# A change to a kernel

A Trainium2 kernel in raw Bass. Each change is traced through the code before it is run; then its result is given, and at the end why.

## The inputs

The reference program's inputs, by name, type and shape:

~~~text
x: float32 [8, 256, 128]
ctx_1024: float32 [8, 256, 128]
mask_BxSxS2_bf1: bool [8, 256, 256]
L0_attn_mem: float32 [64, 128]
L0_attn_wq: float32 [128, 128]
L0_attn_wk: float32 [128, 128]
L0_attn_wv: float32 [128, 128]
L0_attn_wo: float32 [128, 128]
L0_attn_w1: float32 [512, 128]
L0_attn_b1: float32 [512]
L0_attn_w2: float32 [128, 512]
L0_attn_b2: float32 [128]
L0_attn_lin1: float32 [128, 128]
L0_attn_lin2: float32 [128, 128]
L0_attn_alpha: float32 []
L0_attn_theta: float32 []
L0_xattn_wq: float32 [128, 128]
L0_xattn_bq: float32 [128]
L0_xattn_wk: float32 [128, 128]
L0_xattn_bk: float32 [128]
L0_xattn_wv: float32 [128, 128]
L0_xattn_bv: float32 [128]
L0_xattn_wo: float32 [128, 128]
L0_xattn_bo: float32 [128]
L0_ffn_router_w: float32 [8, 128]
L0_ffn_w1: float32 [8, 128, 512]
L0_ffn_w2: float32 [8, 512, 128]
L1_attn_W_Q: float32 [128, 128]
L1_attn_W_K: float32 [128, 128]
L1_attn_W_V: float32 [128, 128]
L1_xattn_igate_w: float32 [8, 384]
L1_xattn_igate_b: float32 [8]
L1_xattn_fgate_w: float32 [8, 384]
L1_xattn_fgate_b: float32 [8]
L1_xattn_out_w: float32 [128]
L1_ffn_gate_w: float32 [8, 128]
L1_ffn_gate_b: float32 [8]
L1_ffn_expert_w: float32 [8, 128, 128]
L1_ffn_expert_b: float32 [8, 128]
~~~

## The kernel

This version passes the check below. Parts that the changes do not touch are left out, as marked.

~~~python
from contextlib import ExitStack
import concourse.bass as bass
from concourse import mybir
F32 = mybir.dt.float32
BF16 = mybir.dt.bfloat16
U8 = mybir.dt.uint8
U32 = mybir.dt.uint32
ALU = mybir.AluOpType
ACT = mybir.ActivationFunctionType
AX = mybir.AxisListType
P = 128
B, S, D = 8, 256, 128
NB = 2
STEPS = B // NB
T = NB * S
# ... lines 16 to 23 left out
KB = P + WIN
# ... lines 25 to 33 left out
H2, DH2 = 8, 16
# ... lines 35 to 38 left out
TERMS = [(0, 0), (0, 1), (0, 2), (1, 0), (1, 1), (2, 0)]
class Signal:
    def __init__(self, sem, per=1, primed=0, extra=0):
        self.sem, self.per, self.primed, self.extra = sem, per, primed, extra
    def count(self, step):
        return self.per + (self.extra if is_first(step) else 0)
    def at(self, step, n=None):
        n = self.count(step) if n is None else n
        return self.sem, self.before(step)[1] + n
# ... lines 48 to 56 left out
class Chain:
    def __init__(self, eng, links, step):
        self.eng, self.links, self.step, self.n = eng, links, step, 0
    def link(self, ins, apart=None):
        self.n += 1
        ins.then_inc(self.links.sem, 1)
        if apart:
            wait_apart(self.eng, apart, *self.links.at(self.step, self.n))
        else:
            self.eng.wait_ge(*self.links.at(self.step, self.n))
    def mark(self, ins):
        self.n += 1
        ins.then_inc(self.links.sem, 1)
        return self.n
    def wait(self, n):
        self.eng.wait_ge(*self.links.at(self.step, n))
    def close(self):
        assert self.n == self.links.count(self.step), (self.links.sem, self.n)
def decoder_kernel(nc, a, out, parts_dram):
    with ExitStack() as ctx:
        def sb(name, shape, dt=F32, scope=ctx):
            return scope.enter_context(nc.sbuf_tensor(name, shape, dt))
        def signal(name, per=1, primed=0, extra=0):
            return Signal(ctx.enter_context(nc.semaphore(name)), per, primed, extra)
        bank = [ctx.enter_context(nc.psum_tensor(f"bank{i}", [P, 512], F32)) for i in range(8)]
# ... lines 82 to 145 left out
        NU = NB * QC
        MU_C = NB * H2
# ... lines 148 to 153 left out
        pTb_copied = signal("pTb_copied", NU, extra=1)
# ... lines 155 to 171 left out
        upd_pe = signal("upd_pe")
# ... lines 173 to 185 left out
        ctxT = sb("ctxT", [P, T], scope=stacks)
        def counted_on(old, per):
            return Signal(old.sem, per, primed=old.before(STEPS)[1])
        b_x_loaded = signal("b_x_loaded", 32)
        ctxT_loaded = signal("ctxT_loaded", 16)
        masks_loaded = signal("masks_loaded", 32)
# ... lines 192 to 196 left out
        lin1 = signal("lin1")
        lin_ready = signal("lin_ready")
        g_ready = signal("g_ready", 2)
        merged = signal("merged")
        merged_tr = signal("merged_tr")
# ... lines 202 to 210 left out
        kf_ready = signal("kf_ready")
# ... lines 212 to 214 left out
        k_saved = signal("k_saved", 16)
        q_saved = [signal(f"q_saved{j}", 16) for j in range(3)]
# ... lines 217 to 242 left out
        xt_m = counted_on(scores_a, NB)
# ... lines 244 to 249 left out
        slots_ready = counted_on(max_a, 1)
        x_twice = counted_on(exp_a, 1)
        scattered = signal("scattered", 16 * PAIRS)
        rows_loaded = [signal(f"rows_loaded{j}", 16) for j in range(2)]
        rows_tr = counted_on(norm_a, 2)
        rowsT_ready = counted_on(pT_a, 2)
        up_ready = signal("up_ready", 2 * FC)
        he_ready = signal("he_ready", 2 * FC)
        down_ready = signal("down_ready", 2)
        rows_out = counted_on(pTa_copied, 2)
# ... lines 260 to 267 stand in the diff
        rstd_1 = counted_on(mx_tr, 4)
        norm_1 = counted_on(neg_max_ready, 2 * NC)
        x_tr_1 = counted_on(sT_ready, 2)
        xt_1 = counted_on(exp_ready, 2)
        q_c = counted_on(pv_ready, 1)
        k_c = counted_on(o_copied, 1)
        v_c = counted_on(o_tr, 1)
# ... lines 275 to 279 left out
        var_5 = counted_on(o_tok_ready, 1)
        rstd_5 = counted_on(s_ready, 2)
        norm_5 = counted_on(r_scored, NC)
# ... lines 283 to 299 left out
        cs_ready = counted_on(ranks, MU_C)
        v2_ready = signal("v2_ready")
        MU = NB * H2
        DEEP = 3
        eu_ready = counted_on(k_copied, MU)
        decay_made = counted_on(v_copied, MU)
        decay_ready = signal("decay_ready", MU)
        c_ready = signal("c_ready", MU)
# ... lines 308 to 312 left out
        pooled_ready = counted_on(qk_ready, 1)
        rep_ready = counted_on(v_ready, 1)
        fl_ready = counted_on(q_copied, 1)
        fmax_ready = counted_on(oT_copied, 1)
        fe_ready = counted_on(vT_copied, 1)
        f_units = [(2 * cc + c, half) for cc in range(NC // 2) for half in range(2) for c in range(2)]
        FU = len(f_units)
        f_ready = signal("f_ready", FU)
        f_act = signal("f_act", FU)
        f_added = signal("f_added", FU // 2)
        out_saved = signal("out_saved", 16)
# ... lines 324 to 329 stand in the diff
        pool_c = counted_on(pred_a, 1)
        scope_a = ExitStack()
        xin = sb("xin", [P, NB, KW], scope=scope_a)
        xtok = sb("xtok", [P, NC + 1, P], scope=scope_a)
# ... lines 334 to 355 left out
        stage.close()
# ... lines 357 to 412 left out
        stage.close()
        stage = ExitStack()
        fb_row = sb("fb_row", [1, 1, E * P], scope=stage)
        fb_m = sb("fb_m", [1, E * P], BF16, scope=stage)
        stage.close()
# ... lines 418 to 424 stand in the diff
        Y = sb("Y", [P, NC, P], scope=scope_c)
        R = sb("R", [P, NC, P], scope=scope_c)
        mix_sum = sb("mix_sum", [P, NC, P], scope=scope_c)
        pair_rows = sb("pair_rows", [P, PAIRS, P], scope=scope_c)
        spot_i = sb("spot_i", [P, PAIRS], U32, scope=scope_c)
        pair_gate = sb("pair_gate", [P, PAIRS], scope=scope_c)
        bn = sb("bn", [P, NC, 6], scope=scope_c)
        mv = sb("mv", [P, NC, 2], scope=scope_c)
        log_var = sb("log_var", [P, NC], scope=scope_c)
        rstd = sb("rstd", [P, NC], scope=scope_c)
        bn_2 = sb("bn_2", [P, NC, 6], scope=scope_c)
        mv_2 = sb("mv_2", [P, NC, 2], scope=scope_c)
        log_var_2 = sb("log_var_2", [P, NC], scope=scope_c)
        rstd_2 = sb("rstd_2", [P, NC], scope=scope_c)
        c_ctxT = sb("c_ctxT", [P, T], scope=scope_c)
        ctx_tok = sb("ctx_tok", [P, NC, P], scope=scope_c)
        o5 = sb("o5", [P, NB, 2, S], scope=scope_c)
        o_tok = sb("o_tok", [P, NC, P], scope=scope_c)
        pooled_rep = sb("pooled_rep", [P, NB, P], scope=scope_c)
        fl = sb("fl", [P, NB, E], scope=scope_c)
        ftop = sb("ftop", [P, NB, 8], scope=scope_c)
        fe = sb("fe", [P, NB, E], scope=scope_c)
        fs = sb("fs", [P, 2, NB], scope=scope_c)
        fgate = sb("fgate", [P, NB, E], scope=scope_c)
# ... lines 449 to 453 left out
        stage.close()
# ... lines 455 to 461 left out
        gi, gf, gl, cs, ga, pm, gm = (hT[0:NB * H2, k, half * S:(half + 1) * S] for k in range(FC) for half in range(2) if (k, half) != (FC - 1, 1))
        pb2 = sb("pb2", [NB * H2, S], BF16, scope=stage)
        a_col = sb("a_col", [P, 2, NC, H2], scope=stage)
        em_col = sb("em_col", [P, 2, NC, H2], scope=stage)
        decay = sb("decay", [P, DEEP, S + P], scope=stage)
        cT = sb("cT", [P, 2, 4, S + P], scope=stage)
        den = sb("den", [P, NC, H2], scope=stage)
        hh = o_tok[:].rearrange("p c (h d) -> p c h d", d=DH2)
        hm = sb("hm", [P, 2, NC * H2], scope=stage)
        hrs = sb("hrs", [P, NC * H2], scope=stage)
        gl_act = cT[:].rearrange("p g j s -> p (g j s)")[:, 0:2048].rearrange("p (n f) -> p n f", n=4)
# ... lines 473 to 478 stand in the diff
        def chunks(i):
            return NC + (1 if is_first(i) else 0)
        def s_banks(u):
# ... lines 482 to 489 left out
        def c_bank(n):
            return bank[6 + n % 2]
# ... lines 492 to 531 left out
        def _(sp):
            for dst, src in first_w:
                sp.dma_start(dst, src).then_inc(first_loaded.sem, 16)
            def load_xin(i):
                sp.dma_start(xin[:, :, M:KW], a["xT"][:, bass.ds(i * T, T)].rearrange("d (b t) -> d b t", b=NB)).then_inc(xin_loaded.sem, 16)
            def load_xtok(i):
                sp.dma_start(xtok[:, 0:NC, :], a["x"].rearrange("b s d -> (b s) d")[bass.ds(i * T, T), :].rearrange("(c p) d -> p c d", p=P)).then_inc(xtok_loaded.sem, 16)
            load_xin(0)
            for dst, src in loads_w:
                sp.dma_start(dst, src).then_inc(load_w.sem, 16)
            load_xtok(0)
            sp.wait_ge(*sums_zero.at(0))
            for dst, src in late_w:
                sp.dma_start(dst, src).then_inc(late_loaded.sem, 16)
# ... lines 546 to 553 left out
            def load_x(i):
                rows_of = bass.ds(i * T, T)
                sp.dma_start(xT_in[:], a["xT"][:, rows_of]).then_inc(b_x_loaded.sem, 16)
                sp.dma_start(x_in[:], a["x"].rearrange("b s d -> (b s) d")[rows_of, :].rearrange("(c p) d -> p c d", p=P)).then_inc(b_x_loaded.sem, 16)
            def load_masks(i):
                rows_of = bass.ds(i * T, T)
                sp.dma_start(mask_q[:], a["mask_BxSxS2_bf1"].rearrange("b q k -> (b q) k")[rows_of, :].rearrange("(c p) k -> p c k", p=P)).then_inc(masks_loaded.sem, 16)
                sp.dma_start(mask_k[:], a["maskT"].rearrange("b k q -> (b k) q")[rows_of, :].rearrange("(c p) q -> p c q", p=P)).then_inc(masks_loaded.sem, 16)
            def load_ctxT(i):
                sp.dma_start(ctxT[:], a["ctxT"][:, bass.ds(i * T, T)]).then_inc(ctxT_loaded.sem, 16)
            def save_k(i):
                sp.wait_ge(*k_parts_ready.at(i))
                sp.dma_start(parts_dram[0].rearrange("j d t -> d j t"), k_parts[:]).then_inc(k_saved.sem, 16)
            def save_q(i):
                for j in range(3):
                    sp.wait_ge(*q_parts_ready.at(i, j + 1))
                    sp.dma_start(parts_dram[1, j], q_parts[:, j, :]).then_inc(q_saved[j].sem, 16)
            def stack_k(i):
                sp.wait_ge(*k_saved.at(i))
                for s in range(2):
                    for r, (_, part) in enumerate(TERMS):
                        lo = (2 * r + s) * DH1
                        sp.dma_start(k_stack[lo:lo + DH1, :, s, :], of_heads(0, part)[DH1 * s:DH1 * (s + 1)]).then_inc(k_stacked.sem, 16)
            def stack_q(i):
                for j in range(3):
                    sp.wait_ge(*q_saved[j].at(i))
                    for r in [r for r, term in enumerate(TERMS) if term[0] == j]:
# ... lines 581 to 605 left out
            sp.wait_ge(*x_twice.at(STEPS - 1))
            def load_rows(e):
                sp.dma_start(rows[0:ROWS, e % 2], expert_in[e * SLOTS:(e + 1) * SLOTS].rearrange("(t p) d -> p t d", p=ROWS)).then_inc(rows_loaded[e % 2].sem, 16)
            for e in range(2):
                load_rows(e)
            def load_ctx(i):
# ... lines 612 to 632 stand in the diff
                if i + 1 < STEPS:
                    sp.wait_ge(*pre_ready.at(i))
                    load_ctx(i + 1)
                    sp.wait_ge(*v2_ready.at(i))
                    load_ctx_tok(i + 1)
# ... lines 638 to 646 stand in the diff
        @block.gpsimd
        def _(pool):
            def select(made, tile, op, fill, base, pattern, channel):
                made.link(pool.affine_select(out=tile, in_=tile, compare_op=op, fill=fill, base=base,
                                             pattern=pattern, channel_multiplier=channel))
            made = Chain(pool, zeros_made, 0)
# ... lines 653 to 661 left out
            made.close()
# ... lines 663 to 675 left out
            made = Chain(pool, masks_made, 0)
# ... lines 677 to 686 left out
            made.close()
# ... lines 688 to 690 left out
            def split_k(i):
                pool.wait_ge(*kh_ready.at(i))
                pool_chain = Chain(pool, pool_b, i)
                pool_chain.link(pool.tensor_tensor(kr[:], kf[:], k_parts[:, 0, :], ALU.subtract), passed)
                pool_chain.link(pool.tensor_copy(k_parts[:, 1, :], kr[:]))
                pool.tensor_tensor(k_parts[:, 2, :], kr[:], k_parts[:, 1, :], ALU.subtract).then_inc(k_parts_ready.sem, 1)
                pool_chain.close()
            def masks(i):
                wait_apart(pool, passed, *masks_loaded.at(i))
                pool.tensor_scalar(add_q[:], mask_q[:], -1.0, -NEG, ALU.add, ALU.mult)
                pool.tensor_scalar(add_k[:], mask_k[:], -1.0, -NEG, ALU.add, ALU.mult).then_inc(masks_ready.sem, 1)
            def mix(i, following):
# ... lines 703 to 707 left out
                pool.tensor_tensor(vT_all[:, bass.ds(i * T, T)], Xm[:].rearrange("p c d -> p (c d)"), Xm[:].rearrange("p c d -> p (c d)"), ALU.add).then_inc(x_twice.sem, 1)
# ... lines 709 to 711 left out
                for n in range(PAIRS):
                    pool.indirect_dma_start(expert_in, bass.IndirectOffsetOnAxis(slot_i[:, n:n + 1], 0), Xm[:, n % NC, :], None).then_inc(scattered.sem, 16)
            split_k(0)
            masks(0)
            residual(0)
            pool.wait_ge(*slots_zero.at(0))
            with pool.Fori(0, STEPS - 1) as i:
# ... lines 719 to 725 stand in the diff
            def gather(i):
                wait_apart(pool, passed, *spots_ready.at(i))
                for b in range(NB):
                    for n in [j * NC + b * QC + c for j in range(2) for c in range(QC)]:
                        pool.indirect_dma_start(pair_rows[:, n, :], None, expert_out, bass.IndirectOffsetOnAxis(spot_i[:, n:n + 1], 0)).then_inc(gathered[b].sem, 16)
            def context_values(i):
# ... lines 732 to 734 left out
                pool.tensor_scalar(v2_aug[:, :, :, 0:DH2], ctx_tok[:].rearrange("p c (h d) -> p c h d", h=H2), float(DH2) ** -0.5, None, ALU.mult).then_inc(v2_ready.sem, 1)
# ... lines 736 to 755 left out
        def _(pe):
# ... lines 757 to 762 left out
            def swa_and_gradients(i):
# ... lines 764 to 788 left out
                def transposes(u):
# ... lines 790 to 792 left out
                    else:
                        pe.wait_ge(*pTa_copied.at(i, u))
                        pe.wait_ge(*pTb_copied.at(i, u))
# ... lines 796 to 804 left out
                def outputs(u):
                    b, c = units[u]
                    s = u % 2
                    pe.wait_ge(*pTb_copied.at(i, u + 1))
# ... lines 809 to 914 left out
            last.then_inc(upd_pe.sem, 1)
            def head(i, n):
                if n < FC:
                    if n == 0:
                        pe.wait_ge(*b_x_loaded.at(i))
                        pe.wait_ge(*kf_ready.at(i))
# ... lines 921 to 923 left out
                if n == 4:
                    pe.wait_ge(*hT_b.at(i))
                    pe.matmul(bank[1][:], w["L0_attn_lin1T"][:], vT_all[:, bass.ds(i * T, T)], start=True, stop=True).then_inc(lin1.sem, 1)
                if n == 5:
                    pe.wait_ge(*g_ready.at(i, 1))
# ... lines 929 to 934 left out
                if n == 7:
                    pe.wait_ge(*merged.at(i))
                    for c in range(NC):
                        last = pe.transpose(bank[1][:, c * P:(c + 1) * P], g1[:, c * P:(c + 1) * P], ident[:])
                    last.then_inc(merged_tr.sem, 1)
# ... lines 940 to 947 left out
            def keys(i):
                pe.wait_ge(*ctxT_loaded.at(i))
                pe.matmul(bank[1][:], w["L0_xattn_wkT"][:], ctxT[:], start=True, stop=True).then_inc(k_b.sem, 1)
# ... lines 951 to 1070 left out
            def experts():
# ... lines 1072 to 1091 left out
                def down(e):
                    pe.wait_ge(*he_ready.at(e))
                    for part in range(2):
                        if e > 0:
                            pe.wait_ge(*rows_out.at(e - 1, part + 1))
# ... lines 1097 to 1110 left out
            def first(i, n):
                par = i % 2
# ... lines 1113 to 1120 left out
                if n == 1:
# ... lines 1122 to 1124 left out
                    pe.matmul(bank[1][:], w["L1_attn_W_Q"][:], XT[:, par, :], start=True, stop=True).then_inc(q_c.sem, 1)
                    pe.matmul(bank[0][:], w["L1_attn_W_K"][:], XT[:, par, :], start=True, stop=True).then_inc(k_c.sem, 1)
# ... lines 1127 to 1159 left out
                if n == 6:
                    for c in range(NC):
                        pe.wait_ge(*norm_1.at(i, NC + c + 1))
                        last = pe.transpose(bank[0][:, c * P:(c + 1) * P], X[:, par, c, :], ident[:])
# ... lines 1164 to 1174 left out
            def gate_products(i, j):
                for b in range(NB):
                    src = XT[:, i % 2, b * S:(b + 1) * S] if j == 0 else c_ctxT[:, b * S:(b + 1) * S]
                    last = pe.matmul(bank[1][0:32 + NB * H2, 0:S], gates_w[:, b, j, :], src,
                                     start=(j == 1 and b == 0), stop=(j == 0 and b == NB - 1))
                return last
            def second(i, following):
                par = i % 2
                def decays(n):
                    if n >= 2:
                        pe.wait_ge(*decay_made.at(i, n - 1))
                    pe.matmul(e_bank(n)[:, 0:S], head_sel[:, n, :], neg_pm[:, par, :], start=True, stop=True).then_inc(eu_ready.sem, 1)
                def context_scores(n):
                    b, h = n // H2, n % H2
# ... lines 1189 to 1196 stand in the diff
                    pe.wait_ge(*c_ready.at(i, 4 * n + 4))
                    for c, lo, q0, width in ((0, 0, 0, S), (1, S, P, P)):
                        for j in range(4):
                            last = pe.matmul(bank[2 + b][32 * j:32 * j + 32, g * S + q0:g * S + q0 + width],
                                             v2_aug[:, b * QC + c, 4 * g + j, :], cT[:, g, j, lo:lo + width],
# ... lines 1202 to 1206 left out
                        for g in range(2):
                            last = pe.transpose(bank[2 + b][:, (c * 2 + g) * P:(c * 2 + g + 1) * P], o5[:, b, g, c * P:(c + 1) * P], ident[:])
                    last.then_inc(o5_tr.sem, 1)
# ... lines 1210 to 1218 stand in the diff
                    context_scores(n)
                    if n >= 5 and n % 4 == 1:
                        mixed(n // 4 - 1)
# ... lines 1222 to 1230 left out
                for b in range(NB):
                    for c in range(QC):
                        pe.wait_ge(*norm_4.at(i, b * QC + c + 1))
                        last = pe.transpose(bank[2 + b][:, c * P:(c + 1) * P], X[:, par, b * QC + c, :], ident[:])
                    last.then_inc(x_tr_4.sem, 1)
                for b in range(NB):
                    for c in range(QC):
                        last = pe.matmul(bank[7][:, b * P:(b + 1) * P], X[:, par, b * QC + c, :], ones[:], start=(c == 0), stop=(c == QC - 1))
                last.then_inc(pooled_ready.sem, 1)
                pe.wait_ge(*fb_ready.at(0))
                for n, (c, half) in enumerate(f_units):
# ... lines 1242 to 1269 left out
        def _(act):
            act.wait_ge(*mem_qk.at(0))
            act.copy(qT_mem[:], bank[1][:, 0:M]).then_inc(mem_q_done.sem, 1)
            def swa_and_gradients(i):
                nu = chunks(i)
                act.wait_ge(*qk_ready.at(i))
                act.copy(qT[:], bank[5][:]).then_inc(q_copied.sem, 1)
                for h in range(2, H0):
                    r = slice(DH0 * h, DH0 * h + DH0)
                    act.copy(kpad[r, h, :, M:KW], bank[6][r].rearrange("p (b t) -> p b t", b=NB)).then_inc(k_copied_too.sem, 1)
                act.wait_ge(*v_ready.at(i))
                for b in range(NB):
                    for j, n in enumerate([P, P, M]):
                        act.copy(vtok[0:n, b, j, :], v_banks[b][0:n, j * P:(j + 1) * P]).then_inc(v_copied.sem, 1)
# ... lines 1284 to 1301 left out
                for u, (b, c) in enumerate(units[:nu]):
# ... lines 1303 to 1309 left out
                    else:
                        act.copy(probsT_a[:, s], bank[3][:]).then_inc(pTa_copied.sem, 1)
# ... lines 1312 to 1320 left out
                act.copy(oT[:, 0:T], bank[7][:]).then_inc(oT_copied.sem, 1)
                if is_first(i):
                    act.copy(oT[:, T:T + M], bank[1][:, 0:M]).then_inc(oT_copied.sem, 1)
# ... lines 1324 to 1333 left out
                if is_first(i):
                    act.wait_ge(*swa_ready.at(i))
                    act.copy(vT_mem[:], bank[2][:, 0:M]).then_inc(vT_copied.sem, 1)
                act.wait_ge(*eT_tr.at(i))
                act.copy(etok[:, 0:NC, :], bank[7][:].rearrange("p (c d) -> p c d", c=NC)).then_inc(etok_copied.sem, 1)
                if is_first(i):
                    act.copy(etok[0:M, NC, :], bank[1][0:M, 0:P]).then_inc(etok_copied.sem, 1)
# ... lines 1341 to 1351 left out
            def head(i, n):
# ... lines 1353 to 1355 left out
                if n == 4:
                    act.wait_ge(*k_parts_ready.at(i))
                    act.wait_ge(*lin1.at(i))
                    act.activation(g1[:], bank[1][:], ACT.Tanh, scale=0.5).then_inc(g_ready.sem, 1)
                if n == 6:
                    act.wait_ge(*lin_ready.at(i))
                    act.activation(g2[:], bank[1][:], ACT.Tanh, scale=0.5).then_inc(g_ready.sem, 1)
# ... lines 1363 to 1368 left out
                if n == 8:
                    act.wait_ge(*x_tr_h.at(i))
                    act.copy(XT1[:], bank[1][:]).then_inc(xt_h.sem, 1)
            def keys(i):
                act.wait_ge(*k_b.at(i))
                act.activation(kf[:], bank[1][:], ACT.Identity, bias=x_bk[:, 0:1]).then_inc(kf_ready.sem, 1)
                act.wait_ge(*kf_ready.at(i))
                act.copy(k_parts[:, 0, :], kf[:]).then_inc(kh_ready.sem, 1)
# ... lines 1377 to 1384 left out
            def mix(i, following):
                def copy_outputs(b, half):
# ... lines 1387 to 1389 left out
                    act.copy(o_heads[:, 2 * half:2 * half + 2, :], bank[0][:].rearrange("p (g q) -> p g q", g=2)).then_inc(o_copied.sem, 1)
# ... lines 1391 to 1408 left out
                act.copy(o_T[:], bank[0][:]).then_inc(o_T_ready.sem, 1)
                roots(mv_m, log_var_m, recip_m, var_m, rstd_m, lambda s, n: s.at(i, n))
                for b in range(NB):
                    act.wait_ge(*x_tr_m.at(i, b + 1))
                    act.copy(XTm[:, b * S:(b + 1) * S], bank[7 - b][:, 0:S]).then_inc(xt_m.sem, 1)
# ... lines 1414 to 1428 left out
            def first(i, n):
                par = i % 2
                if n == 0:
                    root(mv, log_var, rstd, var_1, rstd_1, i, 0)
                if n == 1:
                    act.wait_ge(*x_tr_1.at(i, 1))
                    act.copy(XT[:, par, :], bank[0][:]).then_inc(xt_1.sem, 1)
                if n == 2:
                    act.wait_ge(*q_c.at(i))
                    act.copy(aq[:], bank[1][:]).then_inc(aq_ready.sem, 1)
                if n == 3:
                    act.wait_ge(*v_c.at(i))
                    act.copy(av[:], bank[1][:].rearrange("p (c d) -> p c d", c=NC)).then_inc(aq_ready.sem, 1)
# ... lines 1442 to 1450 left out
                if n == 5:
                    for b in range(NB):
                        act.wait_ge(*apT_ready.at(i, b + 1))
                        act.copy(apT[:, b, :], bank[b][:, 0:3 * P]).then_inc(apT_copied.sem, 1)
                if n == 6:
                    root(mv, log_var, rstd, var_1, rstd_1, i, 1)
# ... lines 1457 to 1463 stand in the diff
                    act.activation(gl[:], cs[:], ACT.Ln, bias=1.0).then_inc(ln_ready.sem, 1)
                if n == 9:
                    act.wait_ge(*cols_ready.at(i))
                    act.copy(a_col[:, par].rearrange("p (b c) h -> p c b h", b=NB), cols[:, 0]).then_inc(a_col_ready.sem, 1)
            cols = bank[0][:, 0:2 * NC * H2].rearrange("p (n c b h) -> p n c b h", n=2, c=QC, b=NB)
            def second(i, following):
                par = i % 2
                def copy_mixed(b):
                    act.wait_ge(*pv2_ready.at(i, 2 * b + 2))
                    act.copy(o5[:, b], bank[2 + b][:].rearrange("p (g q) -> p g q", g=2)).then_inc(o5_copied.sem, 1)
                if i > 0:
                    act.preload_act_table_set(LOG_EXP)
                act.activation(em_col[:, par].rearrange("p (b c) h -> p c b h", b=NB), cols[:, 1], ACT.Exp, scale=-1.0).then_inc(em_col_ready.sem, 1)
                act.wait_ge(*a_col_ready.at(i))
                for n in range(MU):
                    b, h = n // H2, n % H2
                    act.wait_ge(*eu_ready.at(i, n + 1))
                    if n >= DEEP:
                        act.wait_ge(*c_ready.at(i, n - DEEP + 1))
                    act.activation(decay[:, n % DEEP, 0:S], e_bank(n)[:, 0:S], ACT.Exp, bias=a_col[:, par, b * QC, h:h + 1])
                    act.activation(decay[:, n % DEEP, S:S + P], e_bank(n)[:, P:S], ACT.Exp, bias=a_col[:, par, b * QC + 1, h:h + 1]).then_inc(decay_made.sem, 1)
# ... lines 1485 to 1494 left out
                act.activation(hm[:, 1, :], hm[:, 0, :], ACT.Ln, bias=eps[:, 0:1], scale=1.0 / DH2).then_inc(rstd2_ready.sem, 1)
# ... lines 1496 to 1500 left out
                for b in range(NB):
                    act.wait_ge(*x_tr_4.at(i, b + 1))
                    act.copy(XT[:, par, b * S:(b + 1) * S], bank[2 + b][:, 0:S]).then_inc(xt_4.sem, 1)
# ... lines 1504 to 1531 left out
        def _(dve):
# ... lines 1533 to 1543 left out
            def swa_and_gradients(i):
# ... lines 1545 to 1550 left out
                def maxima(u):
# ... lines 1552 to 1557 left out
                    for h in range(H0):
                        src = s_banks(u)[h // 2][0:n, (h % 2) * KB:(h % 2) * KB + keys]
# ... lines 1560 to 1572 left out
                for u, (b, c) in enumerate(units[:nu]):
                    s = u % 2
                    dve.wait_ge(*pT_a.at(i, u + 1))
                    if c is None:
                        dve.memset(probsT_b[:, s, 0:1], 0.0).then_inc(pTb_copied.sem, 1)
                    else:
                        dve.tensor_copy(probsT_b[:, s], bank[4][0:WIN]).then_inc(pTb_copied.sem, 1)
# ... lines 1580 to 1584 left out
                dve.tensor_copy(vT_all[:, bass.ds(i * T, T)], bank[0][:]).then_inc(vT_copied.sem, 1)
# ... lines 1586 to 1621 left out
            for n, (new, old, grad, step_of) in enumerate(pairs):
                if n == 2:
                    dve.wait_ge(*upd_pe.at(0))
# ... lines 1625 to 1633 left out
            dve.tensor_tensor(fb_parts[64:65, :], fb_row[:, 0], fb_m[:], ALU.subtract).then_inc(fb_ready.sem, 1)
            def statistics(chain, x, st, m, ready, parts=NB, done=None):
                part = [range(p * NC // parts, (p + 1) * NC // parts) for p in range(parts)]
# ... lines 1637 to 1648 left out
            def head(i, n, chain):
                if n == 4:
                    dve.wait_ge(*g_ready.at(i, 1))
# ... lines 1652 to 1655 left out
                if n == 6:
                    dve.wait_ge(*g_ready.at(i))
                    chain.link(dve.scalar_tensor_tensor(g2[:], g2[:], 1.0, memT[:], ALU.add, ALU.mult))
                    dve.tensor_tensor(g1[:], g1[:], g2[:], ALU.add).then_inc(merged.sem, 1)
                if n == 7:
                    dve.wait_ge(*merged_tr.at(i))
# ... lines 1662 to 1664 left out
                if n == 8:
                    dve.wait_ge(*rstd_h.at(i))
                    for c in range(NC):
                        dve.tensor_scalar(X1[:, c, :], R1[:, c, :], mv_h[:, c, 0:1], recip_h[:, c:c + 1], ALU.subtract, ALU.mult).then_inc(x_norm_h.sem, 1)
                if n == 9:
# ... lines 1670 to 1676 left out
                    dve.tensor_tensor(q_parts[:, 2, :], qr[:], q_parts[:, 1, :], ALU.subtract).then_inc(q_parts_ready.sem, 1)
# ... lines 1678 to 1683 left out
            def mix(i, following):
# ... lines 1685 to 1687 left out
                def negated(m):
# ... lines 1689 to 1696 left out
                    dve.tensor_tensor(dst[64:72], neg_r[:], neg_m[:], ALU.subtract).then_inc(neg_max_ready.sem, 1)
# ... lines 1698 to 1733 left out
                dve.wait_ge(*x_twice.before(i))
                for b in range(NB):
                    dve.wait_ge(*rstd_m.at(i, 2 * (b + 1)))
                    for c in range(b * QC, (b + 1) * QC):
                        dve.tensor_scalar(Xm[:, c, :], Rm[:, c, :], mv_m[:, c, 0:1], recip_m[:, c:c + 1], ALU.subtract, ALU.mult).then_inc(x_norm_m.sem, 1)
# ... lines 1739 to 1745 left out
                dve.tensor_tensor(share[:, 0, :], top[:, :, 1], top[:, :, 0], ALU.subtract).then_inc(share_diff.sem, 1)
# ... lines 1747 to 1765 left out
                dve.tensor_copy(spots_all[:, bass.ds(i * PAIRS, PAIRS)], spot)
                chain.link(dve.tensor_tensor(slot_f[:], spot, trash[:], ALU.subtract))
# ... lines 1768 to 1774 left out
                dve.tensor_tensor(gates_all[:, bass.ds(i * PAIRS, PAIRS)], share[:, 2:4, :].rearrange("p j c -> p (j c)"), kept, ALU.mult)
                chain.close()
            def experts():
# ... lines 1778 to 1783 left out
                def rows_of(e):
                    for part in range(2):
                        dve.wait_ge(*down_ready.at(e, part + 1))
                        if e >= 2:
# ... lines 1788 to 1797 stand in the diff
            def first(i, n, chain):
                par = i % 2
                if n == 0:
                    chain.link(dve.tensor_copy(pair_gate[:], gates_all[:, i * PAIRS:(i + 1) * PAIRS]))
# ... lines 1802 to 1818 left out
                if n == 1:
                    dve.wait_ge(*rstd_1.at(i, 2))
                    for c in range(NC):
                        dve.tensor_scalar(X[:, par, c, :], mix_sum[:, c, :], mv[:, c, 0:1], rstd[:, c:c + 1], ALU.subtract, ALU.mult).then_inc(norm_1.sem, 1)
# ... lines 1823 to 1833 left out
                if n == 4:
# ... lines 1835 to 1838 left out
                    for c in range(NC):
                        last = dve.scalar_tensor_tensor(mix_sum[:, c, :], bank[0][:, c * P:(c + 1) * P], ast[:, 3, c:c + 1], X[:, par, c, :], ALU.mult, ALU.add)
                        if c % QC == QC - 1:
                            done.append(dve_c1.at(i, chain.mark(last)))
                    statistics(chain, mix_sum, bn, mv, var_1, done=done)
                if n == 5:
                    dve.wait_ge(*rstd_1.at(i))
# ... lines 1846 to 1855 stand in the diff
                    chain.link(dve.tensor_tensor_scan(cs[:], ones16[:], gf[:], 0.0, ALU.mult, ALU.add))
                    chain.link(dve.tensor_tensor(ga[:], gi[:], cs[:], ALU.subtract))
                    chain.link(dve.tensor_tensor_scan(pm[:], ones16[:], ga[:], NEG, ALU.mult, ALU.max))
                    dve.tensor_tensor(gm[:], cs[:], pm[:], ALU.add).then_inc(pm_ready.sem, 1)
                if n == 8:
                    parts = neg_pm[:, par, :]
                    chain.link(dve.tensor_scalar(parts[0:GR], pm[:], -1.0, None, ALU.mult))
                    chain.link(dve.scalar_tensor_tensor(gi[:], pm[:], -1.0, parts[0:GR], ALU.mult, ALU.subtract))
                    chain.link(dve.tensor_copy(pb2[:], gi[:]))
                    dve.tensor_copy(parts[32:32 + GR], pb2[:])
                    dve.tensor_tensor(parts[64:64 + GR], gi[:], pb2[:], ALU.subtract).then_inc(neg_pm_ready.sem, 1)
                    chain.close()
            def output(i):
# ... lines 1869 to 1871 left out
                for c in range(NC):
                    dve.tensor_scalar(Y[:, c, :], R[:, c, :], mv_2[:, c, 0:1], rstd_2[:, c:c + 1], ALU.subtract, ALU.mult).then_inc(norm_5.sem, 1)
            def second(i, following):
                par = i % 2
                chain = Chain(dve, dve_c2, i)
                chain_1 = Chain(dve, dve_c1, i + 1) if following else None
                h3 = hh.rearrange("p c h d -> p (c h) d")
                hs3 = R[:].rearrange("p c (h d) -> p (c h) d", d=DH2)
                def normaliser(b, part):
                    src = bank[2 + b][:].rearrange("p (c h j) -> p c h j", c=QC, h=H2)
                    cc = slice(b * QC, (b + 1) * QC)
                    ch = slice(b * QC * H2, (b + 1) * QC * H2)
                    wide = [P, QC * H2, DH2]
                    if part == 0:
# ... lines 1886 to 1904 left out
                for n in range(MU):
                    g, j = (n // 4) % 2, n % 4
                    dve.wait_ge(*decay_ready.at(i, n + 1))
                    dve.wait_ge(*cs_ready.at(i, n + 1))
                    if n >= 8 and n % 4 == 0:
                        dve.wait_ge(*pv2_ready.at(i, n // 4 - 1))
                    dve.tensor_tensor(cT[:, g, j, :], c_bank(n)[:, 0:S + P], decay[:, n % DEEP, :], ALU.mult).then_inc(c_ready.sem, 1)
# ... lines 1912 to 1934 left out
                for b in range(NB):
                    dve.wait_ge(*rstd_4.at(i, 2 * (b + 1)))
                    for c in range(b * QC, (b + 1) * QC):
                        dve.tensor_scalar(X[:, par, c, :], R[:, c, :], mv_2[:, c, 0:1], rstd_2[:, c:c + 1], ALU.subtract, ALU.mult).then_inc(norm_4.sem, 1)
# ... lines 1939 to 2004 left out
    for new, old in _TRANSPOSED.items():
# ... lines 2006 to 2022 left out
~~~

## The check

Each version is built for the chip and then run in the instruction-level simulator with its race detector on. The run must end, and the outputs must be finite and agree with the reference within bounds. A version can fail by a data race, a semaphore race, a deadlock, NaN or inf, wrong values, a read of memory that it has not written, or a refusal by the build. The simulator fills memory that was never written with NaN and refuses most reads of bytes that still belong to an earlier tile.

## Change 1, to the kernel above

~~~diff
--- before.py
+++ after.py
@@ -260,8 +260,15 @@
         rows_saved = [signal(f"rows_saved{j}", 16) for j in range(2)]
         c_ctxT_loaded = signal("c_ctxT_loaded", 16)
         ctx_tok_loaded = signal("ctx_tok_loaded", 16)
-        kpad2_zero = counted_on(pTb_copied, 1)
-        kpad2_loaded = signal("kpad2_loaded", 16 * H2)
+        cf_loaded = counted_on(k_saved, 16)
+        cp_saved = counted_on(q_saved[0], 16)
+        xp_saved = counted_on(q_saved[1], 16 * 3)
+        kc_stacked = [counted_on(old, 16 * len(TERMS)) for old in (masks_loaded, b_x_loaded)]
+        qc_stacked = counted_on(ctxT_loaded, 16 * len(TERMS))
+        cp_ready = counted_on(kf_ready, 1)
+        xp_copied = counted_on(g_ready, 2)
+        xp_rest = counted_on(merged, 1)
+        xp_done = counted_on(merged_tr, 1)
         spots_ready = counted_on(pv_a, 1)
         gathered = [signal(f"gathered{b}", 16 * PAIRS // NB) for b in range(NB)]
         var_1 = counted_on(s_read, 2 * NB)
@@ -324,6 +331,7 @@
         fb_ready = counted_on(eT_tr, 1)
         dve_b = signal("dve_b", 32)
         dve_c1 = counted_on(dve_a, 28)
+        dve_cp = counted_on(lin1, 3)
         dve_c2 = counted_on(dve_b, 62)
         dve_h = signal("dve_h", 4)
         pool_b = signal("pool_b", 2)
@@ -418,7 +426,13 @@
         scope_b.close()
         stacks.close()
         scope_c = ExitStack()
-        kpad2 = sb("kpad2", [P, H2, T], scope=scope_c)
+        kc_stack = sb("kc_stack", [DH2 * len(TERMS), 2, H2, T], BF16, scope=scope_c)
+        qc_stack = sb("qc_stack", [DH2 * len(TERMS), H2, T], BF16, scope=scope_c)
+        cf = sb("cf", [P, T], scope=scope_c)
+        cr = sb("cr", [P, T], scope=scope_c)
+        cp = sb("cp", [P, 3, T], BF16, scope=scope_c)
+        xp = sb("xp", [P, 3, T], BF16, scope=scope_c)
+        xr = sb("xr", [P, T], scope=scope_c)
         v2_aug = sb("v2_aug", [P, NC, H2, 32], scope=scope_c)
         X = sb("X", [P, 2, NC, P], scope=scope_c)
         XT = sb("XT", [P, 2, T], scope=scope_c)
@@ -473,6 +487,8 @@
         stage.close()
         scope_c.close()
         expert_in = nc.dram_tensor("expert_in", (E * SLOTS + PAIRS * P, D), F32, kind="Internal").ap()
+        c_parts = nc.dram_tensor("c_parts", (3, P, B * S), BF16, kind="Internal").ap()
+        x_parts = nc.dram_tensor("x_parts", (2, 3, P, T), BF16, kind="Internal").ap()
         expert_out = nc.dram_tensor("expert_out", (E * SLOTS, D), F32, kind="Internal").ap()
         block = ctx.enter_context(nc.Block())
         units = [(b, c) for b in range(NB) for c in range(QC)] + [(0, None)]
@@ -612,21 +628,47 @@
                 sp.dma_start(c_ctxT[:], a["ctxT"][:, bass.ds(i * T, T)]).then_inc(c_ctxT_loaded.sem, 16)
             def load_ctx_tok(i):
                 sp.dma_start(ctx_tok[:], a["ctx_1024"].rearrange("b s d -> (b s) d")[bass.ds(i * T, T), :].rearrange("(c p) d -> p c d", p=P)).then_inc(ctx_tok_loaded.sem, 16)
-            def load_kpad2(i):
-                for h in range(H2):
-                    r = slice(DH2 * h, DH2 * h + DH2)
-                    sp.dma_start(kpad2[r, h, :], a["ctxT"][r, bass.ds(i * T, T)]).then_inc(kpad2_loaded.sem, 16)
+            def load_cf(i):
+                sp.dma_start(cf[:], a["ctxT"][:, i * T:(i + 1) * T]).then_inc(cf_loaded.sem, 16)
+            def save_cp(i):
+                sp.wait_ge(*cp_ready.at(i))
+                sp.dma_start(c_parts[:, :, i * T:(i + 1) * T].rearrange("j d t -> d j t"), cp[:]).then_inc(cp_saved.sem, 16)
+            def stack_kc(i):
+                for r, (_, part) in enumerate(TERMS):
+                    src = c_parts[part, :, i * T:(i + 1) * T].rearrange("(h d) t -> d h t", d=DH2)
+                    sp.dma_start(kc_stack[DH2 * r:DH2 * (r + 1), i % 2], src).then_inc(kc_stacked[i % 2].sem, 16)
+            def stack_qc(i):
+                sp.wait_ge(*xp_copied.at(i, 1))
+                sp.dma_start(x_parts[i % 2, 0], xp[:, 0, :]).then_inc(xp_saved.sem, 16)
+                sp.wait_ge(*xp_copied.at(i, 2))
+                sp.dma_start(x_parts[i % 2, 1], xp[:, 1, :]).then_inc(xp_saved.sem, 16)
+                sp.wait_ge(*xp_done.at(i))
+                sp.dma_start(x_parts[i % 2, 2], xp[:, 2, :]).then_inc(xp_saved.sem, 16)
+                sp.wait_ge(*xp_saved.at(i))
+                if i > 0:
+                    sp.wait_ge(*cs_ready.at(i - 1))
+                for r, (part, _) in enumerate(TERMS):
+                    src = x_parts[i % 2, part].rearrange("(h d) t -> d h t", d=DH2)
+                    sp.dma_start(qc_stack[DH2 * r:DH2 * (r + 1)], src).then_inc(qc_stacked.sem, 16)
+            load_cf(0)
             for e in range(E):
                 if e + 2 < E:
                     sp.wait_ge(*rows_tr.at(e))
                     load_rows(e + 2)
+                if e < STEPS:
+                    save_cp(e)
+                    if e + 1 < STEPS:
+                        load_cf(e + 1)
                 if e == 2:
                     load_ctx(0)
                     load_ctx_tok(0)
-                    sp.wait_ge(*kpad2_zero.at(0))
-                    load_kpad2(0)
+                if e == STEPS:
+                    sp.wait_ge(*cp_saved.at(STEPS - 1))
+                    for i in range(2):
+                        stack_kc(i)
                 sp.wait_ge(*rows_out.at(e))
                 sp.dma_start(expert_out[e * SLOTS:(e + 1) * SLOTS].rearrange("(t p) d -> p t d", p=ROWS), rows_y[0:ROWS, e % 2]).then_inc(rows_saved[e % 2].sem, 16)
+            stack_qc(0)
             def save(i):
                 sp.dma_start(out.rearrange("b s d -> (b s) d")[bass.ds(i * T, T), :].rearrange("(c p) d -> p c d", p=P), Y[:]).then_inc(out_saved.sem, 16)
             for i in range(STEPS):
@@ -638,9 +680,11 @@
                 if i > 0:
                     sp.wait_ge(*norm_5.at(i - 1))
                     save(i - 1)
+                if i + 2 < STEPS:
+                    sp.wait_ge(*cs_ready.at(i))
+                    stack_kc(i + 2)
                 if i + 1 < STEPS:
-                    sp.wait_ge(*c_ready.at(i))
-                    load_kpad2(i + 1)
+                    stack_qc(i + 1)
             sp.wait_ge(*norm_5.at(STEPS - 1))
             save(STEPS - 1)
             sp.wait_ge(*out_saved.before(STEPS))
@@ -719,7 +763,7 @@
                 mix(i, True)
             mix(STEPS - 1, False)
             pool.wait_ge(*scattered.at(STEPS - 1))
-            pool.memset(kpad2[:], 0.0).then_inc(kpad2_zero.sem, 1)
+            pool.wait_ge(*x_twice.at(STEPS - 1))
             pool.memset(v2_aug[:], 0.0).then_inc(pool_c.sem, 1)
             pool.wait_ge(*pool_c.at(0))
             pool.memset(v2_aug[:, :, :, DH2:DH2 + 1], float(DH2) ** -0.5)
@@ -1189,8 +1233,8 @@
                     if n >= 2:
                         pe.wait_ge(*c_ready.at(i, n - 1))
                     for lo, q0, width, c in ((0, b * S, S, 0), (S, b * S + P, P, 1)):
-                        last = pe.matmul(c_bank(n)[:, lo:lo + width], kpad2[:, h, b * S + c * P:b * S + (c + 1) * P],
-                                         XT[:, par, q0:q0 + width], start=True, stop=True)
+                        last = pe.matmul(c_bank(n)[:, lo:lo + width], kc_stack[:, par, h, b * S + c * P:b * S + (c + 1) * P],
+                                         qc_stack[:, h, q0:q0 + width], start=True, stop=True)
                     last.then_inc(cs_ready.sem, 1)
                 def mixed(n):
                     b, g = n // 2, n % 2
@@ -1210,9 +1254,10 @@
                 if i > 0:
                     pe.wait_ge(*f_act.at(i - 1))
                 pe.wait_ge(*neg_pm_ready.at(i))
-                pe.wait_ge(*kpad2_loaded.at(i))
                 pe.wait_ge(*v2_ready.at(i))
                 decays(0)
+                pe.wait_ge(*kc_stacked[par].at(i // 2))
+                pe.wait_ge(*qc_stacked.at(i))
                 for n in range(MU):
                     if n + 1 < MU:
                         decays(n + 1)
@@ -1457,7 +1502,12 @@
                 if n == 7:
                     act.wait_ge(*x_tr_1.at(i))
                     act.copy(XT[:, par, :], bank[0][:]).then_inc(xt_1.sem, 1)
+                    if i > 0:
+                        act.wait_ge(*xp_saved.at(i - 1))
+                    act.copy(xp[:, 0, :], bank[0][:]).then_inc(xp_copied.sem, 1)
                 if n == 8:
+                    act.wait_ge(*xp_rest.at(i))
+                    act.copy(xp[:, 1, :], xr[:]).then_inc(xp_copied.sem, 1)
                     act.wait_ge(*abs_ready.at(i))
                     act.activation(cs[:], gl[:], ACT.Exp, scale=-1.0).then_inc(ef_ready.sem, 1)
                     act.wait_ge(*ef_ready.at(i))
@@ -1788,10 +1838,22 @@
                             dve.wait_ge(*rows_saved[e % 2].at(e // 2 - 1))
                         t = slice(part * (TILES // 2), (part + 1) * (TILES // 2))
                         dve.tensor_copy(rows_y[0:ROWS, e % 2, t, :], bank[2 + part][0:ROWS, 0:TILES // 2 * P].rearrange("p (t d) -> p t d", d=P)).then_inc(rows_out.sem, 1)
+                def split_context(i):
+                    chain = Chain(dve, dve_cp, i)
+                    dve.wait_ge(*cf_loaded.at(i))
+                    if i > 0:
+                        dve.wait_ge(*cp_saved.at(i - 1))
+                    chain.link(dve.tensor_copy(cp[:, 0, :], cf[:]))
+                    chain.link(dve.tensor_tensor(cr[:], cf[:], cp[:, 0, :], ALU.subtract))
+                    chain.link(dve.tensor_copy(cp[:, 1, :], cr[:]))
+                    dve.tensor_tensor(cp[:, 2, :], cr[:], cp[:, 1, :], ALU.subtract).then_inc(cp_ready.sem, 1)
+                    chain.close()
                 columns(0)
                 for e in range(E):
                     if e + 1 < E:
                         columns(e + 1)
+                    if e < STEPS:
+                        split_context(e)
                     rows_of(e)
             def spots(i):
                 dve.tensor_copy(spot_i[:], spots_all[:, bass.ds(i * PAIRS, PAIRS)]).then_inc(spots_ready.sem, 1)
@@ -1846,10 +1908,14 @@
                     for c in range(NC):
                         dve.tensor_scalar(X[:, par, c, :], mix_sum[:, c, :], mv[:, c, 0:1], rstd[:, c:c + 1], ALU.subtract, ALU.mult).then_inc(norm_1.sem, 1)
                 if n == 6:
+                    dve.wait_ge(*xp_copied.at(i, 1))
+                    dve.tensor_tensor(xr[:], XT[:, par, :], xp[:, 0, :], ALU.subtract).then_inc(xp_rest.sem, 1)
                     dve.wait_ge(*pre_ready.at(i))
                     dve.tensor_scalar(gi[:], bank[1][0:GR, 0:S], gates_b[0:GR, 0:1], None, ALU.add)
                     chain.link(dve.tensor_scalar(gf[:], bank[1][32:32 + GR, 0:S], gates_b[32:32 + GR, 0:1], None, ALU.add))
                     dve.scalar_tensor_tensor(gl[:], gf[:], -1.0, gf[:], ALU.mult, ALU.max).then_inc(abs_ready.sem, 1)
+                    dve.wait_ge(*xp_copied.at(i))
+                    dve.tensor_tensor(xp[:, 2, :], xr[:], xp[:, 1, :], ALU.subtract).then_inc(xp_done.sem, 1)
                 if n == 7:
                     dve.wait_ge(*ln_ready.at(i))
                     chain.link(dve.scalar_tensor_tensor(gf[:], gf[:], 0.0, gl[:], ALU.min, ALU.subtract))
~~~

### Trace

1. The diff, in order.
 - Signals: kpad2_zero and kpad2_loaded go. cf_loaded sits on k_saved, cp_saved on q_saved[0], xp_saved on q_saved[1] (48 a step), kc_stacked on masks_loaded and b_x_loaded (96), qc_stacked on ctxT_loaded (96), cp_ready on kf_ready, xp_copied on g_ready, xp_rest on merged, xp_done on merged_tr, dve_cp on lin1 (3).
 - SBUF: kpad2 becomes kc_stack, qc_stack, cf, cr, cp, xp, xr. DRAM: c_parts and x_parts are new.
 - SP: load_cf, save_cp, stack_kc and stack_qc in the expert loop and the step loop.
 - Pool: the kpad2 memset becomes a wait on x_twice.
 - PE: context scores read the bf16 stacks; waits on kc_stacked and qc_stacked.
 - ACT first 7 and 8: copies into xp, the first from bank 0. DVE: split_context, and xr and xp[2] in first 6.

2. Shapes. TERMS has 6 entries and DH2 = 16, so a stack has 96 partitions. `kc_stack[DH2 * r:DH2 * (r + 1), i % 2]` is [16, 8, 512]; the source `"(h d) t -> d h t"` is [16, 8, 512], both bf16. The SBUF side steps partitions through dim 0 only, as the Trainium skill's DMA page requires. The matmul takes lhsT [96, 128] and rhs [96, 256] or [96, 128], both from partition 0, into fp32 PSUM of width at most 256 columns per matmul. Columns lo = 0 and 256 with widths 256 and 128 are unchanged. Legal.

3. Are the values right? The key stack takes the second index of TERMS, the query stack the first. The products are 00, 01, 02, 10, 11, 20, with residuals taken in fp32, so only terms of very small weight drop. The old kpad2 was zero outside head h, so its product was also a sum over 16 rows. Same scale, same result within split rounding.

4. Expert loop, e = 0. SP: load_cf(0) is issued before the loop; then rows_tr(0), load_rows(2), then `sp.wait_ge(*cp_ready.at(i))`, met at 4 + 1 = 5. DVE: columns(0), columns(1), split_context(0), which waits for 16 of cf_loaded above its primed count. columns(1) needs rows 1, already requested. Middle trip e = 2: DVE waits for cp_saved.at(1), issued at SP trip 1, and cf_loaded.at(2), issued in trip 1 after save_cp(1) and ahead of `rows_out.at(e)`. No cycle. e = 3 saves the last part and loads no further cf.
 - cf is rewritten only after cp_ready.at(e), whose instruction follows three chain waits, so its readers are done.
 - split_context makes three links and dve_cp counts 3; the close assertion holds.

5. Does `if e == STEPS` ever run? E is in unseen lines, but ftop holds the top 8 of fl, which has E columns, so E of at least 8 is indicated and e = 4 is reached. There SP waits for cp_saved.at(3). Only one save is ever in flight, because DVE waits for the previous one, so that count means all four landed. stack_kc(0) and (1) then read written DRAM.

6. DRAM queries. The queue does not order a DMA's read after an earlier DMA's write, so waits are needed. stack_qc waits for xp_saved.at(i), all 48, before reading x_parts. Are slots of x_parts reused safely? Step 2 writes slot 0 again; stack_qc(1) had waited for cs_ready.at(0), and PE waited for qc_stacked.at(0) before those scores. The reads of slot 0 were complete.

7. qc_stack is single. `sp.wait_ge(*cs_ready.at(i - 1))` with the full 16 increments precedes its rewrite; matmuls complete in order. kc_stack has two slots: step i + 2 is loaded after cs_ready.at(i). For i = 0, 1 it loads steps 2, 3; then it stops. PE's `kc_stacked[par].at(i // 2)`: steps 0, 2 wait for 128 + 96 and 128 + 192 on masks_loaded; steps 1, 3 the same on b_x_loaded. Later increments cannot meet an earlier wait, since they are issued after cs_ready of that step.

8. The split of the queries. ACT copies XT then xp[0] from bank 0 and increments xp_copied to 1. DVE waits for it, writes xr, increments xp_rest. ACT waits, copies xp[1], count 2. DVE waits for 2 and writes xp[2]. DVE's read of its own xr is covered: ACT's count 2 follows xp_rest. Overwriting xp at the next step: ACT waits for xp_saved.at(i - 1), and DVE inherits that through xp_copied. Closed both ways.

9. Bank 0 has a new reader after the xt_1 increment. Could PE overwrite it? The next visible content of bank 0 is cols, built from DVE's gate rows. The lines of that write are left out; pm_ready is the signal for those rows, and it follows DVE's `xp_copied.at(i, 1)` wait in first 6. The gate products use bank 1. The ordering holds for a cols write that waits for its data.

10. Deadlock through interleaving. DVE first 6 now waits for ACT first 8; before, it needed ACT first 7 through pre_ready. Inside second(i), ACT's decays wait for `c_ready.at(i, n - DEEP + 1)`. If parts are placed one per unit, DVE stops after c_ready 7 while ACT at n = 8 needs only 6, and PE's decays(8) only follows scores(7), which need c_ready 6. It runs. With parts spread two units apart it would not, but the placement is left out, so no cycle is shown. ACT 8 takes xp_rest before abs_ready, and DVE issues xp_rest before its pre_ready wait, so the pair itself has no cycle.

11. SP in the step loop. stack_qc(0) waits only for first(0), whose ctx loads went out at e = 2. In trip i it waits for norm_5(i - 1), cs_ready(i), then first(i + 1) signals; ACT first(i + 1, 7) needs xp_saved.at(i), finished in the previous trip. Nothing there waits for a later SP instruction.

12. Reused semaphores. Each is primed by old.before(STEPS), and the old phase's waits are behind the engines by then: lin1 reaches DVE through g_ready, and the expert phase follows every mix. Another reuse of the same names in unseen lines is not visible.

13. Bytes. The stacks take 16 + 8 KiB; cf, cr, cp, xp, xr take 2 + 2 + 3 + 3 + 2. That is 36 KiB against 16, growth 20 KiB; the total cannot be formed. The load of cf into freed bytes follows `x_twice.at(STEPS - 1)`. DVE's final gates multiply reads share after slot_i; whether share shares bytes with cf cannot be seen. Pool's memset of v2_aug, now at another offset, has both the scattered and the x_twice waits, which covers its own reads of Xm.

14. Weighing. No printed line gives a fault. The riskiest new access is ACT's second read of bank 0, closed by DVE's wait on xp_copied.at(i, 1) ahead of pm_ready; next come the unseen placement of the first() parts, and space. The forecast is a pass.

Verdict before the run: it passes the check (chance of passing: 75 in 100).

### Result

The version passed the check. It also gave the right result on a Trainium2 chip.

## Why change 1 passed

A near version deadlocked:

~~~text
DeadlockException: Deadlock detected!
simulate(): machine quiescent with 10 timeline(s) still parked — deadlock:
  Core 0: DVE waits for an instruction of its own.
  The program has branches, so an instruction said to be still to come may never run.
  Core 0: DVE is stuck at I-6266 (TensorTensor, kernel.py:1847): upd_pe (Sem143) is 2 and must be >= 5. DVE I-6266 (TensorTensor, kernel.py:1847) would add 1, but DVE is stuck at it; 10 more instructions would add to it.
[cut]
~~~

From that version to this one:

~~~diff
--- before.py
+++ after.py
@@ -332,5 +332,5 @@
         dve_b = signal("dve_b", 32)
         dve_c1 = counted_on(dve_a, 28)
-        dve_cp = counted_on(upd_pe, 3)
+        dve_cp = counted_on(lin1, 3)
         dve_c2 = counted_on(dve_b, 62)
         dve_h = signal("dve_h", 4)
~~~

The easiest place to break is the reuse of an old semaphore. `counted_on` primes the new signal with `old.before(STEPS)[1]`, the total that the old signal should have reached over all four steps. That holds only if the old signal was really incremented in each of them.

`dve_cp = counted_on(lin1, 3)` meets the rule: PE's `.then_inc(lin1.sem, 1)` stands in `head(i, n)`, once per step, so the count is 4. The first link of `split_context(0)` raises it to 5 and the wait for 4 + 1 is met.

The near version used `upd_pe`. It is declared with one increment per step, but its only printed increment, `last.then_inc(upd_pe.sem, 1)`, is waited for as `upd_pe.at(0)` and stands outside the step functions. The real count is 1 and the priming is still 4. After the first link the semaphore is 2, while the wait asks for 5: "upd_pe (Sem143) is 2 and must be >= 5".

The stuck TensorTensor I-6266 is likely the `cr` subtraction, the second link. Four calls of three links make 12 increments; one done and one stuck leave the 10 that the message counts. The rule comes from the code, and the message confirms its numbers. The near version on a chip: not run.

The trace in hindsight. The forecast was right, and steps 4 to 8 close the main new waits. Step 12 touched the deciding place but accepted "Each is primed by old.before(STEPS)" without counting whether each old signal really receives that many increments. For `lin1` it does: 4.

Step 10 is false in "PE's decays(8) only follows scores(7), which need c_ready 6". `decays(n + 1)` precedes `context_scores(n)`, so decays(8) follows scores(6), which need c_ready 5. Its conclusion stands.

Step 5 inferred E. Steps 9, 10 and 13 rested on left-out lines for the cols write, the placement of the `first` parts, and space and the bytes of share. The pass settles that the build finds space and that the checker meets no deadlock or race there; the chip result was also right.

To carry over. When a new signal reuses an old semaphore with a base computed as per-step count times steps, count the increments the old signal really receives in the whole kernel; one that fires only once leaves the base too high, and where the next increments come only behind the first new wait, as in a chain of links, that wait can never be met.
